# A change to a kernel

A Trainium2 kernel in raw Bass. Each change is traced through the code before it is run; then its result is given, and at the end why.

## The inputs

From the reference program:

~~~python
kernel_name = 'mk_flamingo_gated_d2_seqx_r8_328ff1'
~~~

The reference program's inputs, by name, type and shape:

~~~text
x: float32 [1, 1024, 128]
ctx_1024: float32 [1, 6404, 128]
mask_Bx1xSxS2_bf1: bool [1, 1, 1024, 6404]
g_xattn: float32 [2]
g_ffn: float32 [2]
L0_xattn_Wq: float32 [128, 128]
L0_xattn_bq: float32 [128]
L0_xattn_Wk: float32 [128, 128]
L0_xattn_bk: float32 [128]
L0_xattn_Wv: float32 [128, 128]
L0_xattn_bv: float32 [128]
L0_xattn_Wo: float32 [128, 128]
L0_xattn_bo: float32 [128]
L0_ffn_gamma: float32 [128]
L0_ffn_beta: float32 [128]
L0_ffn_Wg: float32 [8, 128]
L0_ffn_W1: float32 [8, 128, 512]
L0_ffn_b1: float32 [8, 512]
L0_ffn_W2: float32 [8, 512, 128]
L0_ffn_b2: float32 [8, 128]
L1_xattn_Wv: float32 [128, 128]
L1_xattn_bv: float32 [128]
L1_xattn_Wk: float32 [128, 128]
L1_xattn_bk: float32 [128]
L1_xattn_Wq: float32 [128, 128]
L1_xattn_bq: float32 [128]
L1_xattn_Wo: float32 [128, 128]
L1_xattn_bo: float32 [128]
L1_ffn_W1: float32 [8, 128, 512]
L1_ffn_b1: float32 [8, 512]
L1_ffn_W2: float32 [8, 256, 128]
L1_ffn_b2: float32 [8, 128]
L1_ffn_Wr: float32 [128, 8]
L1_ffn_br: float32 [8]
~~~

## The kernel

This version passes the check below. Parts that the changes do not touch are left out, as marked.

~~~python
from contextlib import ExitStack
import concourse.bass as bass
import numpy as np
from concourse import mybir
F32 = mybir.dt.float32
BF16 = mybir.dt.bfloat16
F8 = mybir.dt.float8e5
U8 = mybir.dt.uint8
U16 = mybir.dt.uint16
I32 = mybir.dt.int32
ALU = mybir.AluOpType
ACT = mybir.ActivationFunctionType
AX = mybir.AxisListType
P = 128
C = 128
H = 16
HD = C // H
TQ = 1024
TK = 6404
QT = TQ // P
NFULL = TK // P
TAIL = TK - NFULL * P
NT = NFULL + 1
HALF = 512
E = 8
FF = 512
EPS = 1e-5
SCALE = float(HD) ** -0.5
MASKED = -1e20
PARTS = 3
KR = PARTS * HD
QKR = PARTS * KR
MROW = 96
ROWS_MAX = MROW
ROWS_EXP = MROW + PARTS
VW = HD + 1
QG = 4
QGW = TQ // QG
RING = 3
STEP = 2
NSTEP = -(-NT // STEP)
PSLOTS = 5
EXB = 3
V_CHUNKS = [(0, 12), (12, 24), (24, 36), (36, NT)]
AHEAD = 8
ENDING = [[("next", 0)], ["turn", ("next", 1)], [("next", 2), ("next", 3)], ["rows", ("next", 4), ("next", 5)],
          [("next", 6)], [("next", 7)]]
ENDING_UNITS = sum(ENDING, [])
AFTER_ROWS = len(ENDING_UNITS) - 1 - ENDING_UNITS.index("rows")
STEP_OUT = 1
STEPS_OF_3 = (5, 10, 15)
MXU = NT + 3
# ... lines 53 to 60 left out
P_FIVES = NT - 4 * (-NT % 5)
def p_slot(t):
    return t % 5 if t < P_FIVES else (t - P_FIVES) % 4
def p_before(t):
    return max(u for u in range(-NT, t) if p_slot(u % NT) == p_slot(t))
assert MXU % 2 == 0 and AHEAD % 2 == 0 and 2 * NT % EXB == 0
assert P_FIVES % 5 == 0 and (NT - P_FIVES) % 4 == 0 and all(t - p_before(t) >= 4 for t in range(NT))
MCH = 5
def width(t):
    return P if t < NFULL else TAIL
def block_kernel(nc, a, out):
    with ExitStack() as ctx:
        def sb(name, shape, dt=F32):
            return ctx.enter_context(nc.sbuf_tensor(name, shape, dt))
        sems = {}
        def sem(name):
            if name not in sems:
                sems[name] = ctx.enter_context(nc.semaphore(name))
            return sems[name]
        k_parts = [nc.dram_tensor(f"k_parts{l}", [C, PARTS, TK], BF16, kind="Internal").ap() for l in range(2)]
        q_rows = [nc.dram_tensor(f"q_rows{l}", [H, PARTS, HD, PARTS, TQ], BF16, kind="Internal").ap() for l in range(2)]
        gate_rows = [nc.dram_tensor(f"gate_rows{l}", [E, TQ], F32, kind="Internal").ap() for l in range(2)]
        ps = ctx.enter_context(nc.psum_tensor("ps", [P, 8, HALF], F32))
        def flat3(t):
            return t[:, :, :].rearrange("p a b -> p (a b)")
        ctx_t = sb("ctx_t", [P, TK])
        w1_1 = ctx_t[:, 0:E * FF].rearrange("p (e f) -> p e f", e=E)
        w2_1 = ctx_t[:, E * FF:E * FF + E * 2 * C].rearrange("p (e t d) -> p e t d", e=E, t=2)
        k_ring = sb("k_ring", [P, RING * TK], BF16)
        q_ring = sb("q_ring", [P, RING * TQ], BF16)
# ... lines 91 to 93 left out
        probs = sb("probs", [P, PSLOTS + 1, TQ])
# ... lines 95 to 99 left out
        big = sb("big", [P, NT * TQ // 4])
# ... lines 101 to 103 left out
        spare = big[:, 2 * E * FF:]
        k_f = spare[:, 0:2 * HALF].rearrange("p (a w) -> p a w", a=2)
        k_rest = spare[:, 2 * HALF:4 * HALF].rearrange("p (a w) -> p a w", a=2)
        k_st = spare[:, 4 * HALF:7 * HALF].bitcast(BF16).rearrange("p (a b w) -> p a b w", a=2, b=PARTS)
        gate_t = spare[0:E, 7 * HALF:7 * HALF + TQ]
        q_f = k_f
        m_run = sb("m_run", [P, 2, TQ])
        x_t = m_run[:, 0, :]
        y_t = m_run[:, 1, :]
# ... lines 113 to 120 left out
        w_att = sb("w_att", [P, 2, 4, C])
        b_col = sb("b_col", [P, 2, 2])
        b_row = sb("b_row", [P, 2, 2, C])
# ... lines 124 to 128 left out
        g_raw = sb("g_raw", [P, 4])
# ... lines 130 to 147 left out
        def mx(slot):
            return ps[:, 2 * slot:2 * slot + 2, :]
        def flat(ap):
            return ap.rearrange("p a b -> p (a b)")
        NCH = -(-TK // HALF)
        chunk_w = [min(HALF, TK - HALF * c) for c in range(NCH)]
        CTX_CHUNKS = [(0, 2 * HALF), (2 * HALF, 6 * HALF), (6 * HALF, TK)]
        ATT_IN, SMALL_IN = 8 * 16, 16 * 9
        FIRST = NT + len(ENDING_UNITS)
        LOOP = H - 2
        LAST2 = FIRST + MXU * LOOP
        LAST = LAST2 + MXU - AHEAD
        MX_OUT = sum(len(u) for u in mx_steps(True)[:STEP_OUT + 1])
        def wait_apart(eng, name, s, value, apart=True):
            eng.wait_ge(s, value)
            if apart and not isinstance(value, int):
                eng.sem_inc(sem(f"{name}_apart"), 1)
        block = ctx.enter_context(nc.Block())
        @block.sync
        def _(sp):
            def setup():
                def attention_weights(l):
                    for n, w in enumerate("qkvo"):
                        sp.dma_start(w_att[:, l, n, :], a[f"w{w}{l}"]).then_inc(sem(f"att_w_in{l}"), 16)
                    for n, w in enumerate("qk"):
                        sp.dma_start(b_col[:, l, n:n + 1], a[f"b{w}{l}"]).then_inc(sem(f"att_w_in{l}"), 16)
                    for n, w in enumerate("vo"):
                        sp.dma_start(b_row[:, l, n, :], a[f"b{w}{l}"].partition_broadcast(P)).then_inc(sem(f"att_w_in{l}"), 16)
                attention_weights(0)
                for c0, c1 in CTX_CHUNKS:
                    sp.dma_start(ctx_t[:, c0:c1], a["ctx_t"][:, c0:c1]).then_inc(sem(f"ctx_in{c0}"), 16)
                attention_weights(1)
                sp.dma_start(g_raw[:, 0:2], a["g_xattn"].partition_broadcast(P)).then_inc(sem("g_in"), 16)
                sp.dma_start(g_raw[:, 2:4], a["g_ffn"].partition_broadcast(P)).then_inc(sem("g_in"), 16)
                for l in range(2):
                    sp.dma_start(w_gate[:, l, :], a[f"w_gate{l}"]).then_inc(sem("small_in"), 16)
                    sp.dma_start(b1_col[:, l, :], a[f"b1_{l}"]).then_inc(sem("small_in"), 16)
                    sp.dma_start(b2_sb[:, l, :], a[f"b2_{l}"]).then_inc(sem("small_in"), 16)
                for n, w in enumerate(("gamma", "beta")):
                    sp.dma_start(gb_row[:, n, :], a[w].partition_broadcast(P)).then_inc(sem("small_in"), 16)
                sp.dma_start(br_row[:, :], a["br"].partition_broadcast(P)).then_inc(sem("small_in"), 16)
                sp.dma_start(w1_0, a["w1_0"].rearrange("e d f -> d e f")).then_inc(sem("experts_in0"), 16)
                sp.dma_start(w2_0.rearrange("p e t d -> p (e t) d"),
                             a["w2_0"].rearrange("e (t f) d -> f (e t) d", f=P)).then_inc(sem("experts_in0"), 16)
            def store_k(l):
                for c in range(NCH):
                    sp.wait_ge(sem(f"k_split{l}"), c + 1)
                    sp.dma_start(k_parts[l][:, :, HALF * c:HALF * c + chunk_w[c]],
                                 k_st[:, c % 2, :, 0:chunk_w[c]]).then_inc(sem(f"k_stored{l}_{c % 2}"), 16)
            def store_q(l):
                for half in range(2):
                    sp.wait_ge(sem(f"q_split{l}"), half + 1)
                    for b in range(PARTS):
                        for d in range(PARTS):
                            sp.dma_start(q_rows[l].rearrange("h b d a w -> b a h d w")[b, d][:, :, HALF * half:HALF * half + HALF],
                                         k_st[:, half, b, :]).then_inc(sem(f"q_stored{l}"), 16)
            def check_mask():
                for c in range(NFULL // MCH):
                    if c > 1:
                        sp.wait_ge(sem("mask_summed"), c - 1)
                    sp.dma_start(mask_stage[c % 2].rearrange("p (t q) -> p t q", q=TQ),
                                 a["mask_t"][c * MCH * P:(c + 1) * MCH * P, :].rearrange("(t p) q -> p t q", p=P)
                                 ).then_inc(sem(f"mask_in{c % 2}"), 16)
                sp.wait_ge(sem("mask_summed"), NFULL // MCH - 1)
                sp.dma_start(mask_stage[0][0:TAIL, 0:TQ], a["mask_t"][NFULL * P:TK, :]).then_inc(sem("mask_in0"), 16)
            def build_mask():
                sp.wait_ge(sem("flag_ready"), 1)
                sp.wait_ge(sem("ffn_done0"), 1)
                with sp.If(sp.value_load(flag[0:1, 0:1], min_val=0, max_val=1) > 0):
                    for c in range(NFULL // MCH):
                        if c:
                            sp.wait_ge(sem("mask_turned"), c)
                        sp.dma_start(mask_stage[0].rearrange("p (t q) -> p t q", q=TQ),
                                     a["mask_t"][c * MCH * P:(c + 1) * MCH * P, :].rearrange("(t p) q -> p t q", p=P)
                                     ).then_inc(sem("mask_again"), 16)
                    sp.wait_ge(sem("mask_turned"), NFULL // MCH)
                    sp.dma_start(mask_stage[0][0:TAIL, 0:TQ], a["mask_t"][NFULL * P:TK, :]).then_inc(sem("mask_again"), 16)
                with sp.Else():
                    sp.nop()
            def load_head(l, h):
                def place(w):
                    return h % RING * w if isinstance(h, int) else sp.snap((h % RING) * w)
                koff, qoff = place(TK), place(TQ)
                if not isinstance(h, int):
                    wait_apart(sp, "sp", sem(f"scored{l}"), h * (2 * NT) - (RING - 1) * 2 * NT)
                for b in range(PARTS):
                    sp.dma_start(k_ring[b * KR:(b + 1) * KR, bass.ds(koff, TK)],
                                 k_parts[l][bass.ds(h * HD, HD)].rearrange("d a w -> (d a) w")
                                 ).then_inc(sem(f"head_in{l}"), 16)
                sp.dma_start(q_ring[0:QKR, bass.ds(qoff, TQ)],
                             q_rows[l][bass.ds(h, 1)].rearrange("h b d a w -> (h b d a) w")).then_inc(sem(f"head_in{l}"), 16)
            def load_heads(l):
                sp.wait_ge(sem("ring_set"), 3 + 2 * l)
                sp.wait_ge(sem(f"k_stored{l}_0"), 16 * (-(-NCH // 2)))
                sp.wait_ge(sem(f"k_stored{l}_1"), 16 * (NCH // 2))
                sp.wait_ge(sem(f"q_stored{l}"), 16 * 18)
                for h in range(RING):
                    load_head(l, h)
                    sp.wait_ge(sem(f"head_in{l}"), 64 * (h + 1))
                if l == 0:
                    check_mask()
                with sp.Fori(RING, H) as h:
                    load_head(l, h)
                    wait_apart(sp, "sp", sem(f"head_in{l}"), 64 * h + 64)
            def spread_gates(l):
                sp.wait_ge(sem(f"gate_t{l}"), 1)
                sp.dma_start(gate_rows[l], gate_t[:, :]).then_inc(sem(f"gate_out{l}"), 16)
                sp.wait_ge(sem(f"gate_out{l}"), 16)
                for e in range(E):
                    sp.dma_start(gate_bc[:, e, :], gate_rows[l][e:e + 1, :].rearrange("e q -> (e q)").partition_broadcast(P)
                                 ).then_inc(sem(f"gate_bc{l}_{e}"), 16)
            sp.dma_start(x_sb[:, :, :], a["x"].rearrange("(t p) c -> p t c", p=P)).then_inc(sem("x_in"), 16)
            setup()
            store_k(0)
            store_q(0)
            load_heads(0)
            store_k(1)
            sp.wait_ge(sem("v_proj1"), NCH)
            sp.wait_ge(sem("k_proj1"), NCH)
            sp.dma_start(w1_1, a["w1_1"].rearrange("e d f -> d e f")).then_inc(sem("experts_in1"), 16)
            sp.dma_start(w2_1.rearrange("p e t d -> p (e t) d"),
                         a["w2_1"].rearrange("e (t f) d -> f (e t) d", f=P)).then_inc(sem("experts_in1"), 16)
            spread_gates(0)
            store_q(1)
            build_mask()
            load_heads(1)
            spread_gates(1)
            sp.wait_ge(sem("x_final"), 1)
# ... lines 276 to 278 left out
        def _(pool):
            chain = [0]
            def link(ins):
                chain[0] += 1
                ins.then_inc(sem("pool_chain"), 1)
                pool.wait_ge(sem("pool_chain"), chain[0])
            def constants():
                link(nc.gpsimd.memset(ident_f[:, :], 0.0))
                nc.gpsimd.affine_select(out=ident_f[:, :], in_=ident_f[:, :], compare_op=ALU.not_equal, fill=1.0,
                                        base=0, pattern=[[-1, P]], channel_multiplier=1).then_inc(sem("ident"), 1)
                pool.wait_ge(sem("ident"), 1)
                nc.gpsimd.tensor_copy(ident_b[:, :], ident_f[:, :]).then_inc(sem("ident"), 1)
                nc.gpsimd.memset(ones_b[:, :], 1.0).then_inc(sem("ones_set"), 1)
                for e in range(E):
                    nc.gpsimd.memset(rank[:, e:e + 1], float(E - e)).then_inc(sem("rank"), 1)
                nc.gpsimd.memset(ones_f[:, :], 1.0).then_inc(sem("rank"), 1)
                nc.gpsimd.memset(m_pad[:, :, :], 0.0).then_inc(sem("rank"), 1)
                nc.gpsimd.tensor_scalar(neg_i[:, :], ident_f[:, :], MASKED, 0.0, ALU.mult, ALU.add).then_inc(sem("rank"), 1)
                pool.wait_ge(sem("rank"), E + 3)
            def v_chunk(l, h, n):
                t0, t1 = V_CHUNKS[n]
                nc.gpsimd.tensor_copy(v_head[:, t0:t1, :], v_all[:, t0:t1, bass.ds(h, 1), :].rearrange("p t o d -> p t (o d)")
                                      ).then_inc(sem(f"v_head{l}"), 1)
            def v_heads(l):
                pool.wait_ge(sem(f"v_set{l}"), NCH + 1)
                if l == 0:
                    pool.wait_ge(sem("v_init"), 2)
                for n in range(len(V_CHUNKS)):
                    v_chunk(l, 0, n)
                with pool.Fori(1, H) as h:
                    for n, (_, t1) in enumerate(V_CHUNKS):
                        pool.wait_ge(sem(f"pv_done{l}"), h * NT + t1)
                        v_chunk(l, h, n)
            constants()
            v_heads(0)
            pool.wait_ge(sem("pv_done0"), (H + 1) * NT)
            v_heads(1)
        @block.scalar
        def _(act):
            A = nc.scalar.activation
            def project_k():
                for c in range(NCH):
                    w = chunk_w[c]
                    act.wait_ge(sem("k_proj0"), c + 1)
                    if c >= 2:
                        act.wait_ge(sem("k_split0"), c - 1)
                        act.wait_ge(sem(f"k_stored0_{c % 2}"), 16 * (c // 2))
                    A(k_f[:, c % 2, 0:w], ps[:, c % 2, 0:w], ACT.Identity, bias=b_col[:, 0, 1:2]).then_inc(sem("k_evac0"), 1)
                    A(k_st[:, c % 2, 0, 0:w], ps[:, c % 2, 0:w], ACT.Identity, bias=b_col[:, 0, 1:2]).then_inc(sem("k_evac0"), 1)
            def set_v(c):
                n = min(4, NFULL - 4 * c)
                act.wait_ge(sem("v_proj0"), c + 1)
                bank = ps[:, 4 + c % 4, :].rearrange("p (t h d) -> p t h d", t=4, h=H)
                A(v_all[:, 4 * c:4 * c + n, :, 0:HD], bank[:, 0:n], ACT.Identity).then_inc(sem("v_set0"), 1)
                if c == NCH - 1:
                    act.wait_ge(sem("v_init"), 2)
                    A(v_all[0:TAIL, NFULL:NT, :, 0:HD], bank[0:TAIL, n:n + 1], ACT.Identity).then_inc(sem("v_set0"), 1)
            def std_of(tag):
                act.wait_ge(sem(f"var_{tag}"), 1)
                A(std[:, :], var_e[:, :], ACT.Sqrt).then_inc(sem(f"std_{tag}"), 1)
            def turned(tag, bank, dst):
                act.wait_ge(sem(f"turned_{tag}"), 2)
                A(dst, flat(ps[:, bank:bank + 2, :]), ACT.Identity).then_inc(sem(f"copied_{tag}"), 1)
            def project_q(l):
                turned(f"q{l}", 4, x_t)
                act.wait_ge(sem(f"k_split{l}"), NCH)
                act.wait_ge(sem(f"k_stored{l}_0"), 16 * (-(-NCH // 2)))
                act.wait_ge(sem(f"k_stored{l}_1"), 16 * (NCH // 2))
                for half in range(2):
                    act.wait_ge(sem(f"q_proj{l}"), half + 1)
                    A(q_f[:, half, :], ps[:, 6 + half, :], ACT.Identity, bias=b_col[:, l, 0:1]).then_inc(sem(f"q_evac{l}"), 1)
                    A(k_st[:, half, 0, :], ps[:, 6 + half, :], ACT.Identity, bias=b_col[:, l, 0:1]).then_inc(sem(f"q_evac{l}"), 1)
            def sum_mask(c):
                act.wait_ge(sem(f"mask_in{c % 2}"), 16 * (c // 2 + 1))
                rows, n = (P, MCH * TQ // 2) if c < NFULL // MCH else (TAIL, TQ // 2)
                if c:
                    act.wait_ge(sem("mask_summed"), c)
                A(mask_junk[0:rows, 0:n], mask_stage[c % 2][0:rows, 0:2 * n].bitcast(U16), ACT.Copy,
                  accum_out=m_sum[0:rows, c:c + 1]).then_inc(sem("mask_summed"), 1)
            def evacuate(l, h, out_unit):
                act.wait_ge(sem(f"pv_done{l}"), h * NT + NT)
                act.wait_ge(sem(f"mx_filled{l}"), out_unit)
                A(o_raw[:, :], ps[:, 7, 0:QGW], ACT.Identity).then_inc(sem(f"o_raw{l}"), 1)
            def exp_head(l, h, out_unit):
                for t in range(NT):
                    k = width(t)
                    act.wait_ge(sem(f"pv_done{l}"), h * NT + (NT + p_before(t) + 1))
                    for half in range(2):
                        u = 2 * t + half
                        act.wait_ge(sem(f"scored{l}"), h * (2 * NT) + (u + 1))
                        A(probs[0:k, p_slot(t), HALF * half:HALF * half + HALF], ps[0:k, 4 + u % EXB, :], ACT.Exp,
                          scale=SCALE).then_inc(sem(f"exp_done{l}"), 1)
                    if t == STEP - 1:
                        evacuate(l, h, out_unit)
            def exp_all(l):
                act.nop().then_inc(sem(f"exp_done{l}"), EXB)
                with act.Fori(0, LOOP) as h:
                    exp_head(l, h, h * MXU + (FIRST + MX_OUT - MXU))
# ... lines 377 to 379 left out
            def gates(l):
                act.wait_ge(sem(f"gate_in{l}"), 1)
                A(ga[:, 1, :, :], ga[:, 0, :, :], ACT.Exp).then_inc(sem(f"gate_exp{l}"), 1)
            def gates_turned(l):
                act.wait_ge(sem(f"gate_turned{l}"), 1)
                A(gate_t[:, :], flat(ps[0:E, 2:4, :]), ACT.Identity).then_inc(sem(f"gate_t{l}"), 1)
            def experts0():
                for u in range(E * 2 * 4):
                    e, t = u // 8, u % 4
                    act.wait_ge(sem("hidden0"), u + 1)
                    if u >= 4:
                        act.wait_ge(sem("gated0"), u - 3)
                    A(h_ring[:, u % 4, :], ps[:, u % 4, :], ACT.Gelu_apprx_tanh,
                      bias=b1_col[:, 0, e * 4 + t:e * 4 + t + 1]).then_inc(sem("act_done0"), 1)
            def experts1():
                for u in range(E * 2):
                    e = u // 2
                    act.wait_ge(sem("hidden1"), 4 * u + 2)
                    for t in range(2):
                        if u >= 2:
                            act.wait_ge(sem("gated1"), 2 * (u - 2) + t + 1)
                        A(h_ring[:, 2 * (u % 2) + t, :], ps[:, t, :], ACT.Silu,
                          bias=b1_col[:, 1, e * 4 + t:e * 4 + t + 1]).then_inc(sem("act_done1"), 1)
            def y_out(l):
                act.wait_ge(sem(f"down{l}"), 2 * E * (4, 2)[l])
                A(y_t, flat(ps[:, 4:6, :]), ACT.Identity).then_inc(sem(f"y_t{l}"), 1)
            act.wait_ge(sem("g_in"), 32)
            A(g_tanh[:, :], g_raw[:, :], ACT.Tanh).then_inc(sem("g_tanh"), 1)
            act.wait_ge(sem("att_w_in0"), ATT_IN)
            std_of("q0")
            project_k()
            project_q(0)
            for c in range(NCH):
                set_v(c)
                if c < NFULL // MCH + 1:
                    sum_mask(c)
            act.wait_ge(sem("mask_summed"), NFULL // MCH + 1)
            exp_all(0)
            turned("o0", 0, x_t)
# ... lines 419 to 436 left out
        def _(dve):
            V = nc.vector
            chain = [0]
            def link(ins):
                chain[0] += 1
                ins.then_inc(sem("dve_chain"), 1)
                dve.wait_ge(sem("dve_chain"), chain[0])
# ... lines 444 to 446 left out
            def settle():
                dve.wait_ge(sem("dve_chain"), chain[0])
            def layer_norm(tag, src, dst, done=None):
                for t in range(QT):
                    note(V.bn_stats(st[:, t, :], src[:, t, :]))
# ... lines 452 to 458 left out
                for t in range(QT):
                    ins = V.tensor_scalar(dst[:, t, :], src[:, t, :], mv[:, t, 0:1], r_std[:, t:t + 1],
                                          ALU.subtract, ALU.mult)
                    ins.then_inc(sem(done), 1) if done else note(ins)
                settle()
            def split(f, parts, rest, w):
                link(V.tensor_tensor(rest[:, 0:w], f[:, 0:w], parts[:, 0, 0:w], ALU.subtract))
                link(V.tensor_copy(parts[:, 1, 0:w], rest[:, 0:w]))
                return V.tensor_tensor(parts[:, 2, 0:w], rest[:, 0:w], parts[:, 1, 0:w], ALU.subtract)
            def split_keys():
                for c in range(NCH):
                    dve.wait_ge(sem("k_evac0"), 2 * (c + 1))
                    split(k_f[:, c % 2, :], k_st[:, c % 2, :, :], k_rest[:, c % 2, :], chunk_w[c]).then_inc(sem("k_split0"), 1)
            def next_keys_values():
                dve.wait_ge(sem("v_head0"), H * len(V_CHUNKS))
                dve.wait_ge(sem("q_stored0"), 16 * 18)
                dve.wait_ge(sem("att_w_in1"), ATT_IN)
                for c in range(NCH):
                    w = chunk_w[c]
                    dve.wait_ge(sem("k_proj1"), c + 1)
                    if c >= 2:
                        dve.wait_ge(sem(f"k_stored1_{c % 2}"), 16 * (c // 2))
                    for dst in (k_f[:, c % 2, 0:w], k_st[:, c % 2, 0, 0:w]):
                        ins = V.tensor_scalar(dst, ps[:, c % 2, 0:w], b_col[:, 1, 1:2], None, ALU.add)
                        ins.then_inc(sem("k_evac1"), 1)
                    dve.wait_ge(sem("k_evac1"), 2 * (c + 1))
                    split(k_f[:, c % 2, :], k_st[:, c % 2, :, :], k_rest[:, c % 2, :], w).then_inc(sem("k_split1"), 1)
                    n = min(4, NFULL - 4 * c)
                    dve.wait_ge(sem("v_proj1"), c + 1)
                    bank = ps[:, 2 + c % 2, :].rearrange("p (t h d) -> p t h d", t=4, h=H)
                    V.tensor_copy(v_all[:, 4 * c:4 * c + n, :, 0:HD], bank[:, 0:n]).then_inc(sem("v_set1"), 1)
                    if c == NCH - 1:
                        V.tensor_copy(v_all[0:TAIL, NFULL:NT, :, 0:HD], bank[0:TAIL, n:n + 1]).then_inc(sem("v_set1"), 1)
            def set_ring(l):
                if l == 0:
                    V.memset(q_ring[2 * 32:MROW, :], 0.0).then_inc(sem("ring_set"), 1)
                else:
                    dve.wait_ge(sem("gated0"), 2 * E * 4)
                V.memset(k_ring[2 * 32:MROW, :], 0.0).then_inc(sem("ring_set"), 1)
                V.memset(k_ring[MROW:P, :], 1.0).then_inc(sem("ring_set"), 1)
            def queries(l):
                for half in range(2):
                    dve.wait_ge(sem(f"q_evac{l}"), 2 * (half + 1))
                    split(q_f[:, half, :], k_st[:, half, :, :], k_rest[:, half, :], HALF).then_inc(sem(f"q_split{l}"), 1)
            def max_tile(l, h, unit, t, slot):
                k = width(t)
                dve.wait_ge(sem(f"mx_filled{l}"), unit + 1)
                if t >= 2:
                    dve.wait_ge(sem(f"mx_done{l}"), unit - 1)
                    V.tensor_tensor(m_run[0:k, t % 2, :], flat(mx(slot)[0:k]), m_run[0:k, t % 2, :], ALU.max
                                    ).then_inc(sem(f"mx_done{l}"), 1)
                else:
                    if not (isinstance(h, int) and h == 0):
                        dve.wait_ge(sem(f"m_joined{l}"), h)
                    V.tensor_copy(m_run[:, t, :], flat(mx(slot))).then_inc(sem(f"mx_done{l}"), 1)
# ... lines 514 to 516 left out
            def reduce_max(l, h, unit, slot):
# ... lines 518 to 520 left out
                dve.wait_ge(sem(f"mx_done{l}"), unit + 1)
                V.tensor_copy(m_pad[:, :, MROW], m_neg[:, 0, :]).then_inc(sem(f"m_split{l}"), 1)
                dve.wait_ge(sem(f"m_split{l}"), h * 4 + 1)
                V.tensor_tensor(m_neg[:, 1, :], m_neg[:, 0, :], m_pad[:, :, MROW], ALU.subtract).then_inc(sem(f"m_split{l}"), 1)
                dve.wait_ge(sem(f"m_split{l}"), h * 4 + 2)
                V.tensor_copy(m_pad[:, :, MROW + 1], m_neg[:, 1, :]).then_inc(sem(f"m_split{l}"), 1)
                dve.wait_ge(sem(f"m_split{l}"), h * 4 + 3)
                V.tensor_tensor(m_pad[:, :, MROW + 2], m_neg[:, 1, :], m_pad[:, :, MROW + 1], ALU.subtract
                                ).then_inc(sem(f"m_split{l}"), 1)
            def set_rows(l, h, unit, slot):
                dve.wait_ge(sem(f"mx_filled{l}"), unit + 1)
                V.tensor_copy(q_ring[MROW:MROW + PARTS, bass.ds((h % RING) * TQ, TQ)],
                              ps[MROW:MROW + PARTS, 2 * slot, :].bitcast(BF16)).then_inc(sem(f"mx_done{l}"), 1)
            def o_norm(l, h, base, slot):
                o = mx(slot)[:, 0, 0:2 * P].rearrange("p (c g d) -> p c g d", c=2, g=QG)
# ... lines 536 to 541 left out
            def one_unit(l, h, kind, unit, slot):
                if kind == "out":
                    o_norm(l, h, unit, slot)
                elif kind == "turn":
                    reduce_max(l, h + 1, unit, slot)
                elif kind == "rows":
                    set_rows(l, h + 1, unit, slot)
                else:
                    what, t = kind
                    max_tile(l, h + (1 if what == "max" else 2), unit, t, slot)
                    if t == NT - 1:
                        join(l, unit)
# ... lines 554 to 632 left out
            def gate_experts0():
                for u in range(E * 2 * 4):
# ... lines 635 to 640 left out
                    V.tensor_tensor(hg_ring[:, u % 8, :], h_ring[:, u % 4, :], gate_bc[:, e, HALF * half:HALF * half + HALF],
                                    ALU.mult).then_inc(sem("gated0"), 1)
            def gate_experts1():
                for u in range(E * 2):
# ... lines 645 to 660 left out
            def ffn_out(l):
# ... lines 662 to 666 left out
                V.scalar_tensor_tensor(out=flat(x_sb), in0=y, scalar=g_tanh[:, 2 + l:3 + l], in1=flat(x_sb),
                                       op0=ALU.mult, op1=ALU.add).then_inc(sem(f"ffn_done{l}" if l == 0 else "x_final"), 1)
            def turn_mask():
                dve.wait_ge(sem("flag_ready"), 1)
                with dve.If(dve.value_load(flag[0:1, 0:1], min_val=0, max_val=1) > 0):
                    dve.wait_ge(sem("q_stored1"), 16 * 18)
                    V.memset(big[:, NFULL * TQ // 4:], 0.0).then_inc(sem("mask_tail"), 1)
                    for c in range(NFULL // MCH + 1):
                        dve.wait_ge(sem("mask_again"), 16 * (c + 1))
# ... lines 676 to 684 left out
            set_ring(0)
            dve.wait_ge(sem("x_in"), 16)
            layer_norm("q0", x_sb, x_n, "xn_q0")
            split_keys()
            queries(0)
            maxima(0)
            attention_out(0)
            dve.wait_ge(sem("small_in"), SMALL_IN)
# ... lines 693 to 711 left out
        def _(pe):
            def keys(l, c):
                w = chunk_w[c]
                if l == 0:
                    for c0, _ in CTX_CHUNKS:
                        if c * HALF == c0:
                            pe.wait_ge(sem(f"ctx_in{c0}"), 16)
                if c >= 2:
                    pe.wait_ge(sem(f"k_evac{l}"), 2 * (c - 1))
                pe.matmul(ps[:, c % 2, 0:w], w_att[:, l, 1, :], ctx_t[:, HALF * c:HALF * c + w],
                          start=True, stop=True).then_inc(sem(f"k_proj{l}"), 1)
            def values(l, c, bank, banks):
                if c >= banks:
                    pe.wait_ge(sem(f"v_set{l}"), c - banks + 1)
                for t in range(4 * c, min(4 * c + 4, NT)):
                    mm = pe.matmul(ps[0:width(t), bank + c % banks, P * (t % 4):P * (t % 4) + P],
                                   ctx_t[:, P * t:P * t + width(t)], w_att[:, l, 2, :], start=True, stop=True)
                mm.then_inc(sem(f"v_proj{l}"), 1)
# ... lines 730 to 735 left out
            def queries(l):
                turn(f"q{l}", lambda t: x_n[:, t, :], 4, f"xn_q{l}", QT)
                pe.wait_ge(sem(f"copied_q{l}"), 1)
                for half in range(2):
                    pe.matmul(ps[:, 6 + half, :], w_att[:, l, 0, :], x_t[:, HALF * half:HALF * half + HALF],
                              start=True, stop=True).then_inc(sem(f"q_proj{l}"), 1)
# ... lines 742 to 750 left out
            def max_tile(l, unit, slot, koff, qoff, t, masked):
                if not (isinstance(unit, int) and unit < 2):
                    wait_apart(pe, "pe", sem(f"mx_done{l}"), unit - 1, masked or t == NT - 1)
                for half in range(2):
                    mm = score(mx(slot)[:, half, :], koff, qoff, t, half, ROWS_MAX, masked)
                mm.then_inc(sem(f"mx_filled{l}"), 1)
# ... lines 757 to 779 left out
            def weigh(l, h, t):
                k = width(t)
                if t == 0:
                    pe.wait_ge(sem(f"o_raw{l}"), h + 1)
                for n, (t0, _) in enumerate(V_CHUNKS):
                    if t == t0:
                        pe.wait_ge(sem(f"v_head{l}"), h * len(V_CHUNKS) + (n + 1))
                wait_apart(pe, "pe", sem(f"exp_done{l}"), h * (2 * NT) + (2 * t + 2 + EXB), t == NT - 1)
                for g in range(QG):
                    mm = pe.matmul(ps[32 * g:32 * g + VW, 7, 0:QGW], v_head[0:k, t, :], probs[0:k, p_slot(t), QGW * g:QGW * g + QGW],
                                   start=(t == 0), stop=(t == NT - 1))
                mm.then_inc(sem(f"pv_done{l}"), 1)
            def place(n, w):
                return n % RING * w if isinstance(n, int) else pe.snap((n % RING) * w)
            def one_unit(l, h, kind, unit, slot, at, masked):
                if kind == "out":
                    turn_out(l, h, unit, slot)
                elif kind == "turn":
                    turn_max(l, h + 1, unit, slot)
                elif kind == "rows":
                    turn_rows(l, h + 1, unit, slot)
                else:
                    what, t = kind
                    koff, qoff = at[0 if what == "max" else 1]
                    max_tile(l, unit, slot, koff, qoff, t, masked)
            def head(l, h, base, masked, steps, keys_values=False):
                at = [(place(h + n, TK), place(h + n, TQ)) for n in range(3)]
                wait_apart(pe, "pe", sem(f"mx_done{l}"), base - AFTER_ROWS if not isinstance(h, int) or h < H - 1 else base, masked)
                j = 0
                for s in range(NSTEP):
                    scores = list(range(2 * STEP * s, min(2 * STEP * (s + 1), 2 * NT)))
                    if ("next", 0) in steps[s]:
                        pe.wait_ge(sem(f"head_in{l}"), h * 64 + 192)
                    exp_unit(l, h, *at[0], scores.pop(0), masked)
                    for kind in (steps[s] + [None] * 2)[:2]:
# ... lines 815 to 833 left out
                for t in range(STEP * (NSTEP - 1), NT):
                    weigh(l, h, t)
            def attention(l, masked):
                pe.wait_ge(sem(f"head_in{l}"), 64)
                for unit, kind in enumerate([("max", t) for t in range(NT)] + ENDING_UNITS):
                    if kind == ("next", 0):
                        pe.wait_ge(sem(f"head_in{l}"), 128)
                    one_unit(l, -1, kind, unit, (unit + FIRST) % 2, [(0, 0), (TK, TQ)], masked)
                    if l == 0 and unit % 4 == 3 and unit // 4 < NCH:
                        values(0, unit // 4, 4, 4)
                if l == 0:
                    pe.wait_ge(sem("v_set0"), NCH + 1)
                pe.matmul(ps[:, 7, 0:QGW], ones_b[:, 0:P], ones_b[:, 0:QGW], start=True, stop=True).then_inc(sem(f"pv_done{l}"), NT)
                with pe.Fori(0, LOOP) as h:
                    head(l, h, pe.snap(h * MXU + FIRST), masked, mx_steps(True))
                head(l, H - 2, LAST2, masked, mx_steps(False))
                head(l, H - 1, LAST, masked, [["out"] if s == 1 else [] for s in range(NSTEP)], l == 0)
                if l == 0:
                    pe.wait_ge(sem("v_set1"), NCH + 1)
                turn_out(l, H, LAST + 1, 1)
            def attention_out(l):
                turn(f"o{l}", lambda t: o_all[:, t, HD:HD + C], 0, f"o_biased{l}", 1)
                pe.wait_ge(sem(f"copied_o{l}"), 1)
                for t in range(QT):
                    mm = pe.matmul(ps[:, 2 + t // 4, P * (t % 4):P * (t % 4) + P], x_t[:, P * t:P * t + P], w_att[:, l, 3, :],
                                   start=True, stop=True)
                    if t % 4 == 3:
                        mm.then_inc(sem(f"o_proj{l}"), 1)
# ... lines 862 to 907 left out
            def y_out(l):
                pe.wait_ge(sem(f"y_t{l}"), 1)
                for t in range(QT):
                    mm = pe.transpose(ps[:, t // 4, P * (t % 4):P * (t % 4) + P], y_t[:, P * t:P * t + P], ident_f[:, :])
                    if t % 4 == 3:
                        mm.then_inc(sem(f"turned_y{l}"), 1)
            pe.wait_ge(sem("ident"), 2)
            pe.wait_ge(sem("ones_set"), 1)
            pe.wait_ge(sem("att_w_in0"), ATT_IN)
            for c in range(NCH):
                keys(0, c)
            queries(0)
            attention(0, False)
            pe.wait_ge(sem("mask_tot"), 1)
            pe.wait_ge(sem("rank"), E + 3)
# ... lines 923 to 938 left out
def kernel(x, ctx_1024, mask_Bx1xSxS2_bf1, g_xattn, g_ffn, **w):
# ... lines 940 to 961 left out
    args = {n[3:]: nc.dram_tensor(n, v.shape, mybir.dt.from_np(v.dtype), kind="ExternalInput").ap() for n, v in arrays.items()}
    out = nc.dram_tensor("out", [TQ, C], F32, kind="ExternalOutput").ap()
# ... lines 964 to 967 left out
~~~

## The check

Each version is built for the chip and then run in the instruction-level simulator with its race detector on. The run must end, and the outputs must be finite and agree with the reference within bounds. A version can fail by a data race, a semaphore race, a deadlock, NaN or inf, wrong values, a read of memory that it has not written, or a refusal by the build. The simulator fills memory that was never written with NaN and refuses most reads of bytes that still belong to an earlier tile.

## Change 1, to the kernel above

~~~diff
--- before.py
+++ after.py
@@ -36,6 +36,7 @@
 VW = HD + 1
 QG = 4
 QGW = TQ // QG
+KST = 3
 RING = 3
 STEP = 2
 NSTEP = -(-NT // STEP)
@@ -65,6 +66,7 @@
     return max(u for u in range(-NT, t) if p_slot(u % NT) == p_slot(t))
 assert MXU % 2 == 0 and AHEAD % 2 == 0 and 2 * NT % EXB == 0
 assert P_FIVES % 5 == 0 and (NT - P_FIVES) % 4 == 0 and all(t - p_before(t) >= 4 for t in range(NT))
+BF_ONES = float(np.array([0x3F803F80], np.uint32).view(np.float32)[0])
 MCH = 5
 def width(t):
     return P if t < NFULL else TAIL
@@ -104,9 +106,11 @@
         spare = big[:, 2 * E * FF:]
         k_f = spare[:, 0:2 * HALF].rearrange("p (a w) -> p a w", a=2)
         k_rest = spare[:, 2 * HALF:4 * HALF].rearrange("p (a w) -> p a w", a=2)
-        k_st = spare[:, 4 * HALF:7 * HALF].bitcast(BF16).rearrange("p (a b w) -> p a b w", a=2, b=PARTS)
+        k_st = spare[:, 4 * HALF:4 * HALF + KST * PARTS * HALF // 2].bitcast(BF16).rearrange("p (a b w) -> p a b w", a=KST, b=PARTS)
         gate_t = spare[0:E, 7 * HALF:7 * HALF + TQ]
-        q_f = k_f
+        q_f = probs[:, 0, :].rearrange("p (a w) -> p a w", a=2)
+        q_rest = probs[:, 1, :].rearrange("p (a w) -> p a w", a=2)
+        q_st = flat3(probs)[:, 2 * TQ:2 * TQ + PARTS * HALF].bitcast(BF16).rearrange("p (a b w) -> p a b w", a=2, b=PARTS)
         m_run = sb("m_run", [P, 2, TQ])
         x_t = m_run[:, 0, :]
         y_t = m_run[:, 1, :]
@@ -154,6 +158,7 @@
         CTX_CHUNKS = [(0, 2 * HALF), (2 * HALF, 6 * HALF), (6 * HALF, TK)]
         ATT_IN, SMALL_IN = 8 * 16, 16 * 9
         FIRST = NT + len(ENDING_UNITS)
+        FIRST_IN = 16 * (PARTS * RING + 1)
         LOOP = H - 2
         LAST2 = FIRST + MXU * LOOP
         LAST = LAST2 + MXU - AHEAD
@@ -162,23 +167,20 @@
             eng.wait_ge(s, value)
             if apart and not isinstance(value, int):
                 eng.sem_inc(sem(f"{name}_apart"), 1)
+        def attention_weights(eng, l):
+            for w in "kqvo":
+                eng.dma_start(w_att[:, l, "qkvo".index(w), :], a[f"w{w}{l}"]).then_inc(sem(f"att_w_in{l}"), 16)
+            for n, w in enumerate("qk"):
+                eng.dma_start(b_col[:, l, n:n + 1], a[f"b{w}{l}"]).then_inc(sem(f"att_w_in{l}"), 16)
+            for n, w in enumerate("vo"):
+                eng.dma_start(b_row[:, l, n, :], a[f"b{w}{l}"].partition_broadcast(P)).then_inc(sem(f"att_w_in{l}"), 16)
         block = ctx.enter_context(nc.Block())
         @block.sync
         def _(sp):
             def setup():
-                def attention_weights(l):
-                    for n, w in enumerate("qkvo"):
-                        sp.dma_start(w_att[:, l, n, :], a[f"w{w}{l}"]).then_inc(sem(f"att_w_in{l}"), 16)
-                    for n, w in enumerate("qk"):
-                        sp.dma_start(b_col[:, l, n:n + 1], a[f"b{w}{l}"]).then_inc(sem(f"att_w_in{l}"), 16)
-                    for n, w in enumerate("vo"):
-                        sp.dma_start(b_row[:, l, n, :], a[f"b{w}{l}"].partition_broadcast(P)).then_inc(sem(f"att_w_in{l}"), 16)
-                attention_weights(0)
                 for c0, c1 in CTX_CHUNKS:
                     sp.dma_start(ctx_t[:, c0:c1], a["ctx_t"][:, c0:c1]).then_inc(sem(f"ctx_in{c0}"), 16)
-                attention_weights(1)
-                sp.dma_start(g_raw[:, 0:2], a["g_xattn"].partition_broadcast(P)).then_inc(sem("g_in"), 16)
-                sp.dma_start(g_raw[:, 2:4], a["g_ffn"].partition_broadcast(P)).then_inc(sem("g_in"), 16)
+                attention_weights(sp, 1)
                 for l in range(2):
                     sp.dma_start(w_gate[:, l, :], a[f"w_gate{l}"]).then_inc(sem("small_in"), 16)
                     sp.dma_start(b1_col[:, l, :], a[f"b1_{l}"]).then_inc(sem("small_in"), 16)
@@ -193,14 +195,14 @@
                 for c in range(NCH):
                     sp.wait_ge(sem(f"k_split{l}"), c + 1)
                     sp.dma_start(k_parts[l][:, :, HALF * c:HALF * c + chunk_w[c]],
-                                 k_st[:, c % 2, :, 0:chunk_w[c]]).then_inc(sem(f"k_stored{l}_{c % 2}"), 16)
+                                 k_st[:, c % KST, :, 0:chunk_w[c]]).then_inc(sem(f"k_stored{l}_{c % KST}"), 16)
             def store_q(l):
                 for half in range(2):
                     sp.wait_ge(sem(f"q_split{l}"), half + 1)
                     for b in range(PARTS):
                         for d in range(PARTS):
                             sp.dma_start(q_rows[l].rearrange("h b d a w -> b a h d w")[b, d][:, :, HALF * half:HALF * half + HALF],
-                                         k_st[:, half, b, :]).then_inc(sem(f"q_stored{l}"), 16)
+                                         q_st[:, half, b, :]).then_inc(sem(f"q_stored{l}"), 16)
             def check_mask():
                 for c in range(NFULL // MCH):
                     if c > 1:
@@ -224,30 +226,35 @@
                     sp.dma_start(mask_stage[0][0:TAIL, 0:TQ], a["mask_t"][NFULL * P:TK, :]).then_inc(sem("mask_again"), 16)
                 with sp.Else():
                     sp.nop()
-            def load_head(l, h):
-                def place(w):
-                    return h % RING * w if isinstance(h, int) else sp.snap((h % RING) * w)
-                koff, qoff = place(TK), place(TQ)
-                if not isinstance(h, int):
-                    wait_apart(sp, "sp", sem(f"scored{l}"), h * (2 * NT) - (RING - 1) * 2 * NT)
+            def place(h, w):
+                return h % RING * w if isinstance(h, int) else sp.snap((h % RING) * w)
+            def load_keys(l, h):
+                koff = place(h, TK)
                 for b in range(PARTS):
                     sp.dma_start(k_ring[b * KR:(b + 1) * KR, bass.ds(koff, TK)],
                                  k_parts[l][bass.ds(h * HD, HD)].rearrange("d a w -> (d a) w")
                                  ).then_inc(sem(f"head_in{l}"), 16)
-                sp.dma_start(q_ring[0:QKR, bass.ds(qoff, TQ)],
+            def load_queries(l, h):
+                sp.dma_start(q_ring[0:QKR, bass.ds(place(h, TQ), TQ)],
                              q_rows[l][bass.ds(h, 1)].rearrange("h b d a w -> (h b d a) w")).then_inc(sem(f"head_in{l}"), 16)
+            def load_first_keys(l):
+                sp.wait_ge(sem("ring_set"), l + 2)
+                sp.wait_ge(sem("ring_ones"), l + 1)
+                for n in range(KST):
+                    sp.wait_ge(sem(f"k_stored{l}_{n}"), 16 * len(range(n, NCH, KST)))
+                for h in range(RING):
+                    load_keys(l, h)
+            def load_first_queries(l):
+                sp.wait_ge(sem(f"q_stored{l}"), 16 * 18)
+                sp.wait_ge(sem(f"head_in{l}"), FIRST_IN - 16)
+                for h in range(RING):
+                    load_queries(l, h)
+                    sp.wait_ge(sem(f"head_in{l}"), FIRST_IN + 16 * h)
             def load_heads(l):
-                sp.wait_ge(sem("ring_set"), 3 + 2 * l)
-                sp.wait_ge(sem(f"k_stored{l}_0"), 16 * (-(-NCH // 2)))
-                sp.wait_ge(sem(f"k_stored{l}_1"), 16 * (NCH // 2))
-                sp.wait_ge(sem(f"q_stored{l}"), 16 * 18)
-                for h in range(RING):
-                    load_head(l, h)
-                    sp.wait_ge(sem(f"head_in{l}"), 64 * (h + 1))
-                if l == 0:
-                    check_mask()
                 with sp.Fori(RING, H) as h:
-                    load_head(l, h)
+                    wait_apart(sp, "sp", sem(f"scored{l}"), h * (2 * NT) - (RING - 1) * 2 * NT)
+                    load_keys(l, h)
+                    load_queries(l, h)
                     wait_apart(sp, "sp", sem(f"head_in{l}"), 64 * h + 64)
             def spread_gates(l):
                 sp.wait_ge(sem(f"gate_t{l}"), 1)
@@ -258,8 +265,11 @@
                                  ).then_inc(sem(f"gate_bc{l}_{e}"), 16)
             sp.dma_start(x_sb[:, :, :], a["x"].rearrange("(t p) c -> p t c", p=P)).then_inc(sem("x_in"), 16)
             setup()
+            store_q(0)
             store_k(0)
-            store_q(0)
+            load_first_keys(0)
+            load_first_queries(0)
+            check_mask()
             load_heads(0)
             store_k(1)
             sp.wait_ge(sem("v_proj1"), NCH)
@@ -268,7 +278,9 @@
             sp.dma_start(w2_1.rearrange("p e t d -> p (e t) d"),
                          a["w2_1"].rearrange("e (t f) d -> f (e t) d", f=P)).then_inc(sem("experts_in1"), 16)
             spread_gates(0)
+            load_first_keys(1)
             store_q(1)
+            load_first_queries(1)
             build_mask()
             load_heads(1)
             spread_gates(1)
@@ -282,6 +294,14 @@
                 chain[0] += 1
                 ins.then_inc(sem("pool_chain"), 1)
                 pool.wait_ge(sem("pool_chain"), chain[0])
+            def set_ring(l):
+                if l:
+                    pool.wait_ge(sem("v_head0"), H * len(V_CHUNKS))
+                    pool.wait_ge(sem("gated0"), 2 * E * 4)
+                else:
+                    pool.wait_ge(sem("ones_set"), 1)
+                nc.gpsimd.memset(k_ring[MROW:P, :].bitcast(F32), BF_ONES).then_inc(sem("ring_ones"), 1)
+                pool.wait_ge(sem("ring_ones"), l + 1)
             def constants():
                 link(nc.gpsimd.memset(ident_f[:, :], 0.0))
                 nc.gpsimd.affine_select(out=ident_f[:, :], in_=ident_f[:, :], compare_op=ALU.not_equal, fill=1.0,
@@ -289,6 +309,7 @@
                 pool.wait_ge(sem("ident"), 1)
                 nc.gpsimd.tensor_copy(ident_b[:, :], ident_f[:, :]).then_inc(sem("ident"), 1)
                 nc.gpsimd.memset(ones_b[:, :], 1.0).then_inc(sem("ones_set"), 1)
+                set_ring(0)
                 for e in range(E):
                     nc.gpsimd.memset(rank[:, e:e + 1], float(E - e)).then_inc(sem("rank"), 1)
                 nc.gpsimd.memset(ones_f[:, :], 1.0).then_inc(sem("rank"), 1)
@@ -311,7 +332,7 @@
                         v_chunk(l, h, n)
             constants()
             v_heads(0)
-            pool.wait_ge(sem("pv_done0"), (H + 1) * NT)
+            set_ring(1)
             v_heads(1)
         @block.scalar
         def _(act):
@@ -322,9 +343,10 @@
                     act.wait_ge(sem("k_proj0"), c + 1)
                     if c >= 2:
                         act.wait_ge(sem("k_split0"), c - 1)
-                        act.wait_ge(sem(f"k_stored0_{c % 2}"), 16 * (c // 2))
+                    if c >= KST:
+                        act.wait_ge(sem(f"k_stored0_{c % KST}"), 16 * (c // KST))
                     A(k_f[:, c % 2, 0:w], ps[:, c % 2, 0:w], ACT.Identity, bias=b_col[:, 0, 1:2]).then_inc(sem("k_evac0"), 1)
-                    A(k_st[:, c % 2, 0, 0:w], ps[:, c % 2, 0:w], ACT.Identity, bias=b_col[:, 0, 1:2]).then_inc(sem("k_evac0"), 1)
+                    A(k_st[:, c % KST, 0, 0:w], ps[:, c % 2, 0:w], ACT.Identity, bias=b_col[:, 0, 1:2]).then_inc(sem("k_evac0"), 1)
             def set_v(c):
                 n = min(4, NFULL - 4 * c)
                 act.wait_ge(sem("v_proj0"), c + 1)
@@ -341,13 +363,10 @@
                 A(dst, flat(ps[:, bank:bank + 2, :]), ACT.Identity).then_inc(sem(f"copied_{tag}"), 1)
             def project_q(l):
                 turned(f"q{l}", 4, x_t)
-                act.wait_ge(sem(f"k_split{l}"), NCH)
-                act.wait_ge(sem(f"k_stored{l}_0"), 16 * (-(-NCH // 2)))
-                act.wait_ge(sem(f"k_stored{l}_1"), 16 * (NCH // 2))
                 for half in range(2):
                     act.wait_ge(sem(f"q_proj{l}"), half + 1)
                     A(q_f[:, half, :], ps[:, 6 + half, :], ACT.Identity, bias=b_col[:, l, 0:1]).then_inc(sem(f"q_evac{l}"), 1)
-                    A(k_st[:, half, 0, :], ps[:, 6 + half, :], ACT.Identity, bias=b_col[:, l, 0:1]).then_inc(sem(f"q_evac{l}"), 1)
+                    A(q_st[:, half, 0, :], ps[:, 6 + half, :], ACT.Identity, bias=b_col[:, l, 0:1]).then_inc(sem(f"q_evac{l}"), 1)
             def sum_mask(c):
                 act.wait_ge(sem(f"mask_in{c % 2}"), 16 * (c // 2 + 1))
                 rows, n = (P, MCH * TQ // 2) if c < NFULL // MCH else (TAIL, TQ // 2)
@@ -403,12 +422,15 @@
             def y_out(l):
                 act.wait_ge(sem(f"down{l}"), 2 * E * (4, 2)[l])
                 A(y_t, flat(ps[:, 4:6, :]), ACT.Identity).then_inc(sem(f"y_t{l}"), 1)
+            attention_weights(act, 0)
+            act.dma_start(g_raw[:, 0:2], a["g_xattn"].partition_broadcast(P)).then_inc(sem("g_in"), 16)
+            act.dma_start(g_raw[:, 2:4], a["g_ffn"].partition_broadcast(P)).then_inc(sem("g_in"), 16)
             act.wait_ge(sem("g_in"), 32)
             A(g_tanh[:, :], g_raw[:, :], ACT.Tanh).then_inc(sem("g_tanh"), 1)
             act.wait_ge(sem("att_w_in0"), ATT_IN)
             std_of("q0")
+            project_q(0)
             project_k()
-            project_q(0)
             for c in range(NCH):
                 set_v(c)
                 if c < NFULL // MCH + 1:
@@ -468,21 +490,20 @@
             def split_keys():
                 for c in range(NCH):
                     dve.wait_ge(sem("k_evac0"), 2 * (c + 1))
-                    split(k_f[:, c % 2, :], k_st[:, c % 2, :, :], k_rest[:, c % 2, :], chunk_w[c]).then_inc(sem("k_split0"), 1)
+                    split(k_f[:, c % 2, :], k_st[:, c % KST, :, :], k_rest[:, c % 2, :], chunk_w[c]).then_inc(sem("k_split0"), 1)
             def next_keys_values():
                 dve.wait_ge(sem("v_head0"), H * len(V_CHUNKS))
-                dve.wait_ge(sem("q_stored0"), 16 * 18)
                 dve.wait_ge(sem("att_w_in1"), ATT_IN)
                 for c in range(NCH):
                     w = chunk_w[c]
                     dve.wait_ge(sem("k_proj1"), c + 1)
-                    if c >= 2:
-                        dve.wait_ge(sem(f"k_stored1_{c % 2}"), 16 * (c // 2))
-                    for dst in (k_f[:, c % 2, 0:w], k_st[:, c % 2, 0, 0:w]):
+                    if c >= KST:
+                        dve.wait_ge(sem(f"k_stored1_{c % KST}"), 16 * (c // KST))
+                    for dst in (k_f[:, c % 2, 0:w], k_st[:, c % KST, 0, 0:w]):
                         ins = V.tensor_scalar(dst, ps[:, c % 2, 0:w], b_col[:, 1, 1:2], None, ALU.add)
                         ins.then_inc(sem("k_evac1"), 1)
                     dve.wait_ge(sem("k_evac1"), 2 * (c + 1))
-                    split(k_f[:, c % 2, :], k_st[:, c % 2, :, :], k_rest[:, c % 2, :], w).then_inc(sem("k_split1"), 1)
+                    split(k_f[:, c % 2, :], k_st[:, c % KST, :, :], k_rest[:, c % 2, :], w).then_inc(sem("k_split1"), 1)
                     n = min(4, NFULL - 4 * c)
                     dve.wait_ge(sem("v_proj1"), c + 1)
                     bank = ps[:, 2 + c % 2, :].rearrange("p (t h d) -> p t h d", t=4, h=H)
@@ -491,15 +512,14 @@
                         V.tensor_copy(v_all[0:TAIL, NFULL:NT, :, 0:HD], bank[0:TAIL, n:n + 1]).then_inc(sem("v_set1"), 1)
             def set_ring(l):
                 if l == 0:
-                    V.memset(q_ring[2 * 32:MROW, :], 0.0).then_inc(sem("ring_set"), 1)
+                    V.memset(q_ring[2 * 32:MROW, :].bitcast(F32), 0.0).then_inc(sem("ring_set"), 1)
                 else:
                     dve.wait_ge(sem("gated0"), 2 * E * 4)
-                V.memset(k_ring[2 * 32:MROW, :], 0.0).then_inc(sem("ring_set"), 1)
-                V.memset(k_ring[MROW:P, :], 1.0).then_inc(sem("ring_set"), 1)
+                V.memset(k_ring[2 * 32:MROW, :].bitcast(F32), 0.0).then_inc(sem("ring_set"), 1)
             def queries(l):
                 for half in range(2):
                     dve.wait_ge(sem(f"q_evac{l}"), 2 * (half + 1))
-                    split(q_f[:, half, :], k_st[:, half, :, :], k_rest[:, half, :], HALF).then_inc(sem(f"q_split{l}"), 1)
+                    split(q_f[:, half, :], q_st[:, half, :, :], q_rest[:, half, :], HALF).then_inc(sem(f"q_split{l}"), 1)
             def max_tile(l, h, unit, t, slot):
                 k = width(t)
                 dve.wait_ge(sem(f"mx_filled{l}"), unit + 1)
@@ -669,7 +689,6 @@
             def turn_mask():
                 dve.wait_ge(sem("flag_ready"), 1)
                 with dve.If(dve.value_load(flag[0:1, 0:1], min_val=0, max_val=1) > 0):
-                    dve.wait_ge(sem("q_stored1"), 16 * 18)
                     V.memset(big[:, NFULL * TQ // 4:], 0.0).then_inc(sem("mask_tail"), 1)
                     for c in range(NFULL // MCH + 1):
                         dve.wait_ge(sem("mask_again"), 16 * (c + 1))
@@ -685,8 +704,8 @@
             set_ring(0)
             dve.wait_ge(sem("x_in"), 16)
             layer_norm("q0", x_sb, x_n, "xn_q0")
+            queries(0)
             split_keys()
-            queries(0)
             maxima(0)
             attention_out(0)
             dve.wait_ge(sem("small_in"), SMALL_IN)
@@ -834,10 +853,10 @@
                 for t in range(STEP * (NSTEP - 1), NT):
                     weigh(l, h, t)
             def attention(l, masked):
-                pe.wait_ge(sem(f"head_in{l}"), 64)
+                pe.wait_ge(sem(f"head_in{l}"), FIRST_IN)
                 for unit, kind in enumerate([("max", t) for t in range(NT)] + ENDING_UNITS):
                     if kind == ("next", 0):
-                        pe.wait_ge(sem(f"head_in{l}"), 128)
+                        pe.wait_ge(sem(f"head_in{l}"), FIRST_IN + 16)
                     one_unit(l, -1, kind, unit, (unit + FIRST) % 2, [(0, 0), (TK, TQ)], masked)
                     if l == 0 and unit % 4 == 3 and unit // 4 < NCH:
                         values(0, unit // 4, 4, 4)
@@ -914,9 +933,9 @@
             pe.wait_ge(sem("ident"), 2)
             pe.wait_ge(sem("ones_set"), 1)
             pe.wait_ge(sem("att_w_in0"), ATT_IN)
+            queries(0)
             for c in range(NCH):
                 keys(0, c)
-            queries(0)
             attention(0, False)
             pe.wait_ge(sem("mask_tot"), 1)
             pe.wait_ge(sem("rank"), E + 3)
~~~

### Trace

1. Hunks in diff order.
- Constants `KST = 3`, `BF_ONES`.
- `k_st` grows from two slots to three in `spare`; `q_f`, `q_rest`, `q_st` move into `probs`; `gate_t` stays at `7 * HALF`.
- `FIRST_IN`; `attention_weights(eng, l)`, with layer 0 and `g_raw` loaded from the ACT queue.
- `store_k` uses `c % KST` slots and `k_stored{l}_{0,1,2}`; `store_q` reads `q_st`.
- `load_head` splits into key and query loads; `load_first_keys`, `load_first_queries`; new sp order.
- Pool `set_ring` fills `k_ring[96:128]`, with semaphore `ring_ones`; its `pv_done0` wait goes.
- ACT: new `k_stored` waits, waits in `project_q` removed, `project_q(0)` ahead of `project_k`.
- DVE: three slots, uint/float32 view memsets, two `q_stored` waits removed, queries first.
- PE: `head_in` thresholds, queries first.

2. Counts of `head_in`. First keys give 9 × 16 = 144. `FIRST_IN` = 16 × 10 = 160. `load_first_queries` waits for 144, then 160, 176, 192. PE waits for 160 before head 0, 176 before `("next", 0)`, and `h * 64 + 192` in `head`: 192 at h=0. In the Fori, h=3 ends at 256 = 64·3+64. All agree with the old 64 per head.

3. Ring constants. `k_ring` has 3 × 6404 = 19212 bf16, even, so 9606 words; `q_ring` has 3072, so 1536 words. 0x3F803F80 holds two bf16 ones. Pool writes SBUF rows 96..127, DVE rows 64..95, disjoint. sp waits for `ring_set` 2 then 3, and `ring_ones` 1 then 2. Layer 0: q_ring and k_ring give 2; layer 1 adds one. The key DMA over rows 64..71 therefore follows the zero fill.

4. Does Pool's layer-1 fill, or `v_heads(1)` without the `pv_done0` wait, overtake PE? `set_ring(1)` waits for `gated0` = 64. Gating follows `hidden0`, which PE makes after attention(0), and the Trainium skill's TensorE page says matmuls complete in program order. So the last `weigh` and score reads are done. That wait closes both.

5. Queries in `probs`. `q_f` takes slot 0, `q_rest` slot 1, `q_st` 1536 words from 2·TQ, inside six slots of 1024. ACT writes `q_f` and `q_st` part 0, and DVE waits for `q_evac` 2 then 4 before reading. Could exp overwrite `q_st` under the store? Scores need `head_in` 160, the query load follows `q_stored` = 288 = 18 × 16. `check_mask` also follows it. Closed for the printed readers; the aliases in the left-out lines cannot be checked.

6. PSUM with the new order. `queries(0)` uses banks 4..7, `keys` banks 0..1. `values(0, 0..3)` writes banks 4..7 without its own wait, but attention first waits for 160, which follows both `q_evac` pairs through `q_split` and `q_stored`. The max units on banks 0..3 follow `k_stored`, hence the last `k_evac`. No bank conflict here.

7. Start order and deadlock. ACT issues its own weight DMAs (8 × 16 = 128 = `ATT_IN`) before waiting. `project_q(0)` needs PE `queries(0)`, which comes before `keys`; sp's `store_q(0)` precedes `store_k(0)`, and DVE splits queries first. The four orders match. At layer 1, `load_first_keys(1)` needs DVE's `set_ring(1)`; its call place, relative to `turn_mask`, is left out, and matters only on the masked branch.

8. Three key slots, NCH = 13. Slot 0 holds c = 0,3,6,9,12; slot 1 holds 1,4,7,10; slot 2 holds 2,5,8,11. Writers wait before reuse: c=3 for `k_stored_0` ≥ 16, c=7 for `k_stored_1` ≥ 32, c=11 for `k_stored_2` ≥ 48, c=12 for `k_stored_0` ≥ 64. Each value is all stores issued so far on that slot's semaphore, so it cannot be met by another store. `load_first_keys` waits for 80, 64, 64. Slot reuse within `k_st` is sound. `k_rest[c % 2]` in layer 1 loses a store wait at c=2, but the intervening same-engine linked DVE operations follow the earlier reader.

9. Bytes of the third slot. One slot is 3 × 512 bf16 = 768 float32 words. `k_st` starts at spare word 2048: slot 0 is 2048..2815, slot 1 2816..3583, slot 2 3584..4351. `spare` has 13056 − 8192 = 4864 words, so it fits. But `gate_t = spare[0:E, 7 * HALF:7 * HALF + TQ]` is words 3584..4607 on partitions 0..7. Formerly `k_st` ended exactly at 3584; now all of slot 2 lies under `gate_t` on those partitions.

10. Is `gate_t` of layer 0 ordered after the last slot-2 store of layer 1? Keys for layer 1 are made in the last head of layer 0: `head(l, H - 1, ..., l == 0)`, and PE waits for `v_set1` = 14 before `turn_out(l, H)`. So `next_keys_values` runs before attention_out(0) and gating(0). The store of c=11 is issued by sp after `k_split1` ≥ 12, reads `k_st[:, 2, :, :]`, and raises `k_stored1_2` from 48 to 64. ACT later executes `act.wait_ge(sem(f"gate_turned{l}"), 1)` and writes `gate_t[:, :]`.

11. Candidates for the missing order. DVE waits at c=11 for `k_stored1_2` ≥ 48, which covers 2, 5 and 8 only; c=12 waits on slot 0. The old `project_q` waits are removed, and were for layer 1's queries anyway. sp's wait for 64 stands in `load_first_keys(1)`, placed after `spread_gates(0)`, which itself starts with `sp.wait_ge(sem(f"gate_t{l}"), 1)`. So the wait comes after ACT's write. `k_split1` orders the DMA's data, not its finish.

12. Could left-out lines or the queue close it? `gating`, `turn_gates` and the ACT sequence are partly left out, but the diff does not change the left-out lines, and `k_stored1_2` did not exist before, so they cannot wait on it. Later sp DMAs raise `experts_in1` and the like, and the Trainium skill's DMA page says completion is not FIFO per issuing engine. The long delay through the last head and output projection makes an actual overlap unlikely in time, but is no ordering. The DMA read of words 3584..4351, partitions 0..7, and ACT's write of the same words are unordered.

13. For layer 1's `gate_t`, `load_first_keys(1)` has already waited for all stores, so only layer 0 has the hazard. Values would probably still be right, as the DMA has ample time; the race detector is what should refuse it. No other fault was found in the printed lines. Forecast: a data race between the c=11 store of `k_st` slot 2 and the layer-0 write of `gate_t`, present on every run because both instructions are always executed and nothing joins them.

Verdict before the run: it fails with a data race (chance of passing: 8 in 100).

### Result

The version failed with a data race.

~~~text
RaceCondition: Single-core race (core 0)
WRITE(big) without proper synchronization with prior op READ(big) that updates k_stored1_2 to 64, but this WRITE only waited on k_stored1_2 >= 48. The prior op is SDMA packets on HWDGE queue of SP (qSPDynamicHW) engines 0,1,2,3,4,5,6,7,8,9,10,11,12,13,14,15 (#139 on engine 0).
Prior Instruction I-245 :  SP DMACopy wait:S[k_split1]>=12 out=[dt.bfloat16@k_parts1_set+5632:[[6404, 384], [1, 1], [1, 512]]] in=[dt.bfloat16@big_set+23552:[[26112, 128], [512, 3], [1, 512]]] queue=qSPDynamicHW mode=Copy oob_is_err=True cce_op=AluOpType.bypass single_packet=False ant_dge_precooked=False  update:S[k_stored1_2]+=16
Current Instruction I-1809 : ACT Activation wait:S[gate_turned0]>=1 out=[dt.float32@big_set+11776:[[13056, 8], [1, 1024]]] in=[dt.float32@ps_set+1024:[[4096, 8], [1, 1024]], 0, 1, 0] func=ActivationFunctionType.Identity  update:S[gate_t0]++1
~~~

## Trying a fix

Steps 9 to 12 found this fault. The message's READ is I-245, the c=11 store of slot 2, raising `k_stored1_2` to 64; its WRITE is I-1809, the layer-0 `gate_t` write, ordered only after 48. ACT must wait for that last store.

~~~diff
--- before.py
+++ after.py
@@ -401,4 +401,5 @@
                 A(ga[:, 1, :, :], ga[:, 0, :, :], ACT.Exp).then_inc(sem(f"gate_exp{l}"), 1)
             def gates_turned(l):
+                act.wait_ge(sem(f"k_stored1_{KST - 1}"), 16 * len(range(KST - 1, NCH, KST)))
                 act.wait_ge(sem(f"gate_turned{l}"), 1)
                 A(gate_t[:, :], flat(ps[0:E, 2:4, :]), ACT.Identity).then_inc(sem(f"gate_t{l}"), 1)
~~~

Slot 2 has the stores c=2, 5, 8 and 11, so ACT now waits for 64 before `gate_t` is written. Slots 0 and 1 end at spare word 3584 and need no wait. `store_k(1)` precedes `spread_gates(0)` on sp and needs no gate, so no cycle arises; at layer 1 the count is already met. The remaining risk is a second race, likely through an alias of `probs` or `k_ring` in the left-out lines. A pass is likely. Chance of passing: 85 in 100.

The patched version passed the check.

The run confirms that with the wait for 64 the race is gone and no deadlock arises; the patched version was not run on a chip. The patch cures the fault. At layer 1 the same wait adds no order, since `load_first_keys(1)` has already waited for that count. All of change 1 is kept; ACT only gives up writing layer 0's `gate_t` while the slot's last store is still open. The alias risk was guessed from left-out lines, and no second race showed.

## Why change 1 failed

Deciding rule: a wait for a store's full completion increment closes its read of SBUF, as the Trainium skill's DMA page has it. The writer may make that wait itself or be ordered after an engine that made it. A wait for an earlier store's count does not close the read. Within one ring a later packet's write also comes after an earlier packet's read, but nothing is ordered across the DMA engines, and no such order reaches ACT here. Before change 1 `k_st` ended exactly where `gate_t` begins, so the pair needed no order. On a chip nothing orders the pair in the failing version either, and a late read would store gate values as keys; actual harm was not run.

The trace in hindsight. The trace's forecast was right. Steps 9 to 11 decided it: the overlap, the count that was waited for, and the wait placed after `spread_gates(0)`. The message confirms the first two; the third is read from the printed code, and the message is consistent with it. Step 1 is false at "uint/float32 view memsets": the memsets use `.bitcast(F32)` only. The last sentence of step 2 holds only for the totals from 192 on: PE's first two counts are now 160 and 176, where they were 64 and 128. Step 4 rested on left-out gating lines, step 5 on unseen aliases, step 10 on the unseen placement of `next_keys_values` and gating, and step 12 on left-out ACT lines. The result settles step 12: no hidden line orders the pair. The patched version differs from the failing one only in `gates_turned`, so the simulator accepts the remaining moves, including the Pool fill and the `probs` aliases; the masked branch is not shown to have run.

To carry over. When a buffer carved from a shared region gains a slot, recompute its end against the fixed offsets of its neighbours there. For any new overlap, check that the neighbour's writer is ordered, directly or through another engine, after the last DMA of the new slot has finished reading, not merely after the value used to refill it.
